# A change to a kernel

A Trainium2 kernel in Tile for eight cores. Each change is traced through the code before it is run; then its result is given, and at the end why.

## The inputs

From the reference program:

~~~python
kernel_name = 'mk_prb_d1_jaxref_r8_ba71ea'
~~~

The reference program's inputs, by name, type and shape, before any split over the cores:

~~~text
L0_attn_x: bfloat16 [4, 512, 256]
L0_attn_pre_norm_w: bfloat16 [256]
L0_attn_w_a: bfloat16 [256, 256]
L0_attn_w_i: bfloat16 [256, 256]
L0_attn_w_v: bfloat16 [256, 256]
L0_attn_out_proj_w: bfloat16 [256, 256]
L0_attn_decay_bias: bfloat16 [256]
L0_attn_ffn_norm_w: bfloat16 [256]
L0_attn_w_gate_up: bfloat16 [256, 2048]
L0_attn_w_down: bfloat16 [1024, 256]
L0_ffn_w_router: bfloat16 [256, 8]
L0_ffn_w_fc: bfloat16 [8, 256, 256]
L0_ffn_w_proj: bfloat16 [8, 256, 256]
~~~

## The kernel

This version passes the check below.

~~~python
import concourse.bass as bass
import concourse.tile as tile
from concourse import mybir
from concourse.libnrt import PhysicalAddress, get_dma_mask_from_physical, logical_to_physical_core_id
BF = mybir.dt.bfloat16
F32 = mybir.dt.float32
ALU = mybir.AluOpType
ACTF = mybir.ActivationFunctionType
ET = mybir.EngineType
HELD = mybir.DependencyInfo(mybir.DependencyClass.Sync, mybir.DependencyReason.DATA)
def input_shard_spec():
    return {"L0_attn_x": (("core_a", "core_b"), "hbm", None)}
def kernel(tc, ins, outs):
    nc = tc.nc
    out = outs[0]
    x = ins["L0_attn_x"].rearrange("b (t p) c -> p (b t) c", p=128)
    groups = [list(range(8))]
    V, A, G, T = nc.vector, nc.scalar, nc.gpsimd, nc.tensor
    with (
        tc.sbuf_pool(name="w", bufs=1) as wp,
        tc.sbuf_pool(name="s", bufs=1) as sp,
        tc.sbuf_pool(name="r", bufs=8) as rp,
        tc.psum_pool(name="ps", bufs=6) as pp,
        tc.psum_pool(name="acc", bufs=1) as accp,
        tc.manual_schedule(engines={ET.PE, ET.DVE, ET.Activation}),
    ):
        def ps(dt=F32):
            if dt == F32:
                return pp.tile([128, 2, 256], F32, name="ps")
            return pp.tile([128, 4, 256], BF, name="ps")
        def sb(shape, dt, name):
            return sp.tile(shape, dt, name=name)
        x_sb = sb([128, 2, 256], BF, "x_sb")
        nc.sync.dma_start(x_sb[:], x)
        wr = wp.tile([128, 2, 8], BF, name="wr")
        vecs = sb([128, 3, 2], BF, "vecs")
        w_aiv = wp.tile([128, 3, 2, 256], BF, name="w_aiv")
        def ld_vec(n, name):
            with nc.allow_non_contiguous_dma("small vectors"):
                nc.sync.dma_start(vecs[:, n, :], ins[name].rearrange("(k p) -> p k", p=128))
        with nc.allow_non_contiguous_dma("small vectors"):
            nc.scalar.dma_start(wr[:], ins["L0_ffn_w_router"].rearrange("(k p) e -> p k e", p=128))
        for j, n in ((0, "L0_attn_w_a"), (1, "L0_attn_w_i"), (2, "L0_attn_w_v")):
            if j == 1:
                ld_vec(0, "L0_attn_pre_norm_w")
            if j == 2:
                ld_vec(1, "L0_attn_decay_bias")
            nc.sync.dma_start(w_aiv[:, j, :, :], ins[n].rearrange("(k p) d -> p k d", p=128))
        wfc = [wp.tile([128, 2, 2, 256], BF, name=f"wfc{q}") for q in range(4)]
        wpj = [wp.tile([128, 2, 2, 256], BF, name=f"wpj{q}") for q in range(4)]
        wo = wp.tile([128, 2, 256], BF, name="wo")
        wgu = [wp.tile([128, 2, 2, 512], BF, name=f"wgu{h}") for h in range(2)]
        wd = wp.tile([128, 8, 256], BF, name="wd")
        def ld_fc(q):
            nc.sync.dma_start(wfc[q][:], ins["L0_ffn_w_fc"][2 * q : 2 * q + 2].rearrange("e (k p) d -> p e k d", p=128))
        def ld_pj(q):
            nc.sync.dma_start(wpj[q][:], ins["L0_ffn_w_proj"][2 * q : 2 * q + 2].rearrange("e (k p) d -> p e k d", p=128))
        ld_fc(0); ld_fc(1); ld_fc(2); ld_pj(0); ld_fc(3)
        nc.sync.dma_start(wo[:], ins["L0_attn_out_proj_w"].rearrange("(k p) d -> p k d", p=128))
        ld_pj(1); ld_pj(2); ld_pj(3)
        ld_vec(2, "L0_attn_ffn_norm_w")
        gu = ins["L0_attn_w_gate_up"].rearrange("(k p) (g h c) -> p k g h c", p=128, g=2, h=2)
        def ld_gu(h, after=None):
            for k in range(2):
                for g in range(2):
                    ld = nc.sync.dma_start(wgu[h][:, k, g], gu[:, k, g, h, :])
                    if after is not None:
                        tc.add_manual_dep(ld.ins, after.ins.name, HELD)
        ld_gu(0)
        dm = sb([128, 512], BF, "dm")
        V.memset(dm[:], 0.0)
        tiny = sb([128, 8], F32, "tiny")
        V.memset(tiny[:], 0.5)
        ones = sb([128, 128], BF, "ones")
        G.memset(ones[:], 1.0)
        ident = sb([128, 128], BF, "ident")
        G.affine_select(out=ident[:], in_=ones[:], compare_op=ALU.is_equal, fill=0.0, base=0, pattern=[[-1, 128]], channel_multiplier=1)
        eps5 = sb([128, 1], F32, "eps5")
        G.memset(eps5[:], 1e-5)
        eps11 = sb([128, 1], F32, "eps11")
        G.memset(eps11[:], 1e-11)
        eps6 = sb([128, 1], F32, "eps6")
        G.memset(eps6[:], 1e-6)
        onef = sb([128, 1], F32, "onef")
        G.memset(onef[:], 1.0)
        d1 = sb([128, 512], F32, "d1")
        G.memset(d1[:], 0.0)
        states = sb([128, 8, 2], F32, "states")
        qx = sb([128, 2, 4], F32, "qx")
        G.memset(qx[:], 1e-10)
        pick = sb([128, 16], F32, "pick")
        G.memset(pick[:], 0.0)
        vf = sb([128, 3, 2], F32, "vf")
        A.activation(tiny[:, 0:1], tiny[:, 1:2], ACTF.Sqrt)
        def dummy(n, cols=512):
            p = ps()
            for _ in range(n):
                T.matmul(p[:].rearrange("p m n -> p (m n)")[:, 0:cols], dm[:, 0:128], dm[:, 0:cols], start=True, stop=True)
        dummy(5)
        pid = G.partition_id()
        idx = nc.s_assert_within(G.snap(pid + 8 - 9 * (pid % 2)), 0, 14)
        G.memset(pick[:, bass.ds(idx, 1)], 1.0)
        mv = sb([128, 2, 2], F32, "mv")
        sts = [sb([128, 6], F32, f"st{t}") for t in range(2)]
        for t in range(2):
            V.bn_stats(sts[t][:], x_sb[:, t, :])
        for t in range(2):
            V.bn_aggr(mv[:, t, :], sts[t][:])
        sd = sb([128, 2, 2], F32, "sd")
        rg = sb([128, 2, 2], F32, "rg")
        def transposes(src, pt=None, ts=range(2)):
            pt = ps(BF) if pt is None else pt
            for t in ts:
                for k in range(2):
                    T.transpose(pt[:, k, t * 128 : t * 128 + 128], src[:, t, k * 128 : k * 128 + 128], ident[:])
            return pt
        ptx = transposes(x_sb)
        xT = sb([128, 2, 256], BF, "xT")
        dummy(2)
        V.tensor_copy(xT[:], ptx[:, 0:2, :])
        A.activation(sd[:, 1, :], mv[:, :, 1], ACTF.Sqrt, bias=eps11[:], scale=1.0 + 1e-6)
        A.activation(sd[:, 0, :], mv[:, :, 1], ACTF.Sqrt, bias=eps5[:])
        A.activation(tiny[:, 2:3], tiny[:, 1:2], ACTF.Sigmoid)
        V.reciprocal(rg[:, 1, :], sd[:, 1, :])
        V.tensor_copy(vf[:, 0:2], vecs[:, 0:2])
        hb = sb([128, 2, 256], BF, "hb")
        xnb = sb([128, 2, 256], BF, "xnb")
        for t in range(2):
            V.tensor_scalar(hb[:, t, :], x_sb[:, t, :], mv[:, t, 0:1], rg[:, 1, t : t + 1], ALU.subtract, ALU.mult)
        pth = transposes(hb, ts=(0,))
        transposes(hb, pth, (1,))
        pl = ps()[:].rearrange("p m n -> p (m n)")
        for t in range(2):
            for k in range(2):
                T.matmul(pl[:, 8 * t : 8 * t + 8], xT[:, k, t * 128 : t * 128 + 128], wr[:, k, :], start=(k == 0), stop=(k == 1))
        for k in range(2):
            T.matmul(pl[:, 16:24], ones[:], wr[:, k, :], start=(k == 0), stop=(k == 1))
        hT = sb([128, 2, 256], BF, "hT")
        V.reciprocal(rg[:, 0, :], sd[:, 0, :])
        V.tensor_scalar(xnb[:, 0, :], x_sb[:, 0, :], mv[:, 0, 0:1], rg[:, 0, 0:1], ALU.subtract, ALU.mult)
        V.tensor_scalar(hT[:, 0, :], pth[:, 0, :], vf[:, 0, 0:1], None, ALU.mult)
        A.activation(hT[:, 1, :], pth[:, 1, :], ACTF.Copy, scale=vf[:, 0, 1:2])
        V.tensor_scalar(xnb[:, 1, :], x_sb[:, 1, :], mv[:, 1, 0:1], rg[:, 0, 1:2], ALU.subtract, ALU.mult)
        nmean = sb([128, 2], F32, "nmean")
        G.tensor_scalar(nmean[:], mv[:, :, 0], -1.0, None, ALU.mult)
        lr = sb([128, 3, 8], F32, "lr")
        A.copy(lr[:], pl[:, 0:24].rearrange("p (a e) -> p a e", e=8))
        lg = sb([128, 2, 8], F32, "lg")
        lg2 = sb([128, 2, 8], F32, "lg2")
        top = sb([128, 2, 8], F32, "top")
        dv = sb([128, 2], F32, "dv")
        w12 = sb([128, 3, 2], F32, "w12")
        wt = sb([128, 2, 8], BF, "wt")
        for t in range(2):
            G.tensor_scalar(lg2[:, t, :], lr[:, 2, :], nmean[:, t : t + 1], None, ALU.mult)
        G.tensor_add(lg[:], lg2[:], lr[:, 0:2, :])
        def proj(j):
            p = ps()
            for m in range(2):
                for k in range(2):
                    T.matmul(p[:, m, :], w_aiv[:, j, k, m * 128 : m * 128 + 128], hT[:, k, :], start=(k == 0), stop=(k == 1))
            return p
        pa = proj(0)
        pi = proj(1)
        pxn = transposes(xnb)
        pv = proj(2)
        xnT = sb([128, 2, 256], BF, "xnT")
        ig = sb([128, 512], F32, "ig")
        a = sb([128, 512], F32, "a")
        ac = sb([128, 512], F32, "ac")
        sq = sb([128, 512], F32, "sq")
        msl = [slice(0, 256), slice(256, 512)]
        for m in range(2):
            A.activation(a[:, msl[m]], pa[:, m, :], ACTF.Sigmoid, bias=vf[:, 1, m : m + 1])
        for m in range(2):
            V.tensor_scalar(ac[:, msl[m]], a[:, msl[m]], 1e-10, 1.0, ALU.max, ALU.min)
        for t in range(2):
            V.max(top[:, t, :], lg[:, t, :])
        G.tensor_mul(sq[:, msl[0]], a[:, msl[0]], a[:, msl[0]])
        G.tensor_sub(dv[:], top[:, :, 0], top[:, :, 1])
        G.tensor_mul(dv[:], dv[:], rg[:, 0, :])
        G.tensor_mul(sq[:, msl[1]], a[:, msl[1]], a[:, msl[1]])
        A.activation(ig[:], pi[:].rearrange("p m n -> p (m n)"), ACTF.Sigmoid)
        A.copy(xnT[:], pxn[:, 0:2, :])
        A.activation(w12[:, 0, :], dv[:], ACTF.Sigmoid)
        A.activation(tiny[:, 3:4], tiny[:, 1:2], ACTF.Sqrt)
        iv = sb([128, 512], F32, "iv")
        w1 = sb([128, 512], F32, "w1")
        u2 = sb([128, 512], F32, "u2")
        s = sb([128, 512], F32, "s")
        yl = sb([128, 2, 256], BF, "yl")
        mine = sb([128, 2], F32, "mine")
        G.tensor_scalar(w12[:, 1, :], w12[:, 0, :], -1.0, 1.0, ALU.mult, ALU.add)
        G.tensor_sub(w12[:, 2, :], w12[:, 0, :], w12[:, 1, :])
        for t in range(2):
            G.tensor_scalar(lg2[:, t, :], lg[:, t, :], top[:, t, 1:2], w12[:, 1, t : t + 1], ALU.is_ge, ALU.mult)
            G.tensor_scalar(lg[:, t, :], lg[:, t, :], top[:, t, 0:1], w12[:, 2, t : t + 1], ALU.is_ge, ALU.mult)
        G.tensor_add(wt[:], lg[:], lg2[:])
        d1v = d1[:].rearrange("p (c q) -> p c q", q=64)[:, :, 0]
        acv = ac[:].rearrange("p (c q) -> p c q", q=64)[:, :, 0]
        cp = sb([128, 512], F32, "cp")
        V.tensor_scalar(d1v, acv, 1e10, None, ALU.mult)
        for m in range(2):
            V.tensor_tensor_scan(cp[:, msl[m]], ac[:, msl[m]], d1[:, msl[m]], 0.0, ALU.mult, ALU.max)
        for m in range(2):
            V.tensor_mul(iv[:, msl[m]], ig[:, msl[m]], pv[:, m, :])
        for m in range(2):
            V.scalar_tensor_tensor(w1[:, msl[m]], cp[:, msl[m]], 1.0, iv[:, msl[m]], ALU.min, ALU.mult)
        A.activation(s[:, msl[0]], sq[:, msl[0]], ACTF.Sqrt, bias=onef[:], scale=-1.0)
        A.activation(s[:, msl[1]], sq[:, msl[1]], ACTF.Sqrt, bias=onef[:], scale=-1.0)
        for m in range(2):
            V.scalar_tensor_tensor(u2[:, msl[m]], s[:, msl[m]], 1e-4, w1[:, msl[m]], ALU.max, ALU.mult)
        for m in range(2):
            V.tensor_tensor_scan(yl[:, m, :], ac[:, msl[m]], u2[:, msl[m]], 0.0, ALU.mult, ALU.add)
        sent = V.tensor_copy(mine[:], yl[:, :, 255])
        r = [None] * 8
        rw = [None] * 8
        hw = [None] * 8
        wB = [None] * 4
        acc = [accp.tile([128, 256], F32, name=f"acc{t}") for t in range(2)]
        def fc(e):
            q, j = divmod(e, 2)
            ph = ps()
            for m in range(2):
                for k in range(2):
                    T.matmul(ph[:, m, :], wfc[q][:, j, k, m * 128 : m * 128 + 128], xnT[:, k, :], start=(k == 0), stop=(k == 1))
            r[e] = rp.tile([128, 2, 256], BF, name="r")
            A.activation(r[e][:], ph[:], ACTF.Relu)
        def wb(q):
            pw = ps()
            for e in range(2):
                for t in range(2):
                    T.matmul(pw[:, e, t * 128 : t * 128 + 128], wt[:, t, 2 * q + e : 2 * q + e + 1].to_broadcast([128, 128]), ident[:], start=True, stop=True)
            wB[q] = sb([128, 2, 256], BF, f"wB{q}")
            A.copy(wB[q][:], pw[:])
        def rmul(e, eng):
            q, j = divmod(e, 2)
            rw[e] = rp.tile([128, 2, 256], BF, name="rw")
            eng.tensor_mul(rw[e][:], r[e][:], wB[q][:, j, :].unsqueeze(1).to_broadcast([128, 2, 256]))
        def hmul(e):
            hw[e] = rp.tile([128, 2, 256], BF, name="hw")
            V.tensor_mul(hw[e][:], rw[e][:], r[e][:])
        def pj(e, ts=range(2)):
            q, j = divmod(e, 2)
            for t in ts:
                for k in range(2):
                    T.matmul(acc[t][:], hw[e][:, k, t * 128 : t * 128 + 128], wpj[q][:, j, k, :], start=(e == 0 and k == 0), stop=False, skip_group_check=True)
        fc(0); wb(0); fc(1); fc(2); wb(1); fc(3)
        cpe = cp[:].rearrange("p (m j q) -> p m j q", m=2, q=64)
        tot = sb([128, 2, 4], F32, "tot")
        G.tensor_scalar(tot[:], cpe[:, :, :, 63], 1e-10, None, ALU.mult)
        for j in range(1, 4):
            G.tensor_mul(qx[:, :, j], qx[:, :, j - 1], tot[:, :, j - 1])
        P = sb([128, 2, 256], BF, "P")
        for m in range(2):
            G.tensor_mul(P[:, m, :].rearrange("p (j q) -> p j q", q=64), cpe[:, m], qx[:, m, :].unsqueeze(2).to_broadcast([128, 4, 64]))
        with tc.collective(replica_groups=groups, shared_outs=[states[:]], sems=1) as cc:
            (recv,) = cc.sems
            inc = cc.remote_dma_broadcast_einops(states[:], mine[:], remote_sem=recv, repeat="R p f -> S p R f")
            cc.wait_inc(recv, inc, acquire=[states[:]])
        ld_gu(1, sent)
        for q in range(2):
            ld = nc.sync.dma_start(wd[:, 4 * q : 4 * q + 4], ins["L0_attn_w_down"][512 * q : 512 * q + 512].rearrange("(k p) d -> p k d", p=128))
            tc.add_manual_dep(ld.ins, sent.ins.name, HELD)
        po = [ps() for _ in range(2)]
        def out_proj(t, y, start):
            for k in range(2):
                T.matmul(po[t][:, 0, :], y[:, k, tk[t]], wo[:, k, :], start=(start and k == 0), stop=(not start and k == 1), skip_group_check=True)
        tk = [slice(0, 128), slice(128, 256)]
        for t in range(2):
            out_proj(t, yl, True)
        fc(4); wb(2); fc(5)
        rmul(2, G); rmul(3, G)
        rmul(0, V); rmul(1, V); hmul(0)
        s_in = sb([128, 2], F32, "s_in")
        jk = sb([128, 2, 8], F32, "jk")
        yc = sb([128, 2, 256], BF, "yc")
        for m in range(2):
            V.scalar_tensor_tensor(jk[:, m], states[:, :, m], 1.0, pick[:, 0:8], ALU.mult, ALU.mult, accum_out=s_in[:, m : m + 1])
        x1 = sb([128, 2, 256], F32, "x1")
        h2 = sb([128, 2, 256], BF, "h2")
        h2T = sb([128, 2, 256], BF, "h2T")
        xf = sb([128, 2, 256], F32, "xf")
        ssq = sb([128, 2], F32, "ssq")
        junk = sb([128, 2, 256], BF, "junk")
        r2 = sb([128, 2], F32, "r2")
        for t in range(2):
            for m in range(2):
                V.tensor_scalar(yc[:, m, tk[t]], P[:, m, tk[t]], s_in[:, m : m + 1], None, ALU.mult)
            out_proj(t, yc, False)
        hmul(1)
        pj(0); pj(1)
        for t in range(2):
            V.tensor_add(x1[:, t, :], po[t][:, 0, :], xnb[:, t, :])
            A.activation(junk[:, t, :], x1[:, t, :], ACTF.Square, accum_out=ssq[:, t : t + 1])
            A.activation(ssq[:, t : t + 1], ssq[:, t : t + 1], ACTF.Sqrt, bias=eps6[:], scale=1.0 / 256)
        A.activation(tiny[:, 4:5], tiny[:, 1:2], ACTF.Silu)
        rmul(4, G); rmul(5, G)
        hmul(2)
        pj(2)
        V.tensor_copy(vf[:, 2], vecs[:, 2])
        def norm2(t):
            V.reciprocal(r2[:, t : t + 1], ssq[:, t : t + 1])
            V.tensor_scalar(h2[:, t, :], x1[:, t, :], r2[:, t : t + 1], None, ALU.mult)
            pt2 = transposes(h2, ps(BF), (t,))
            hmul(3 + t)
            for k in range(2):
                V.tensor_scalar(h2T[:, k, tk[t]], pt2[:, k, tk[t]], vf[:, 2, k : k + 1], None, ALU.mult)
        norm2(0)
        acts = [[None] * 2 for _ in range(2)]
        def gate_up(t, h, mid=None):
            pg, pu = ps(), ps()
            for g, p in ((0, pg), (1, pu)):
                p = p[:].rearrange("p m n -> p (m n)")
                for f in range(4):
                    for k in range(2):
                        T.matmul(p[:, f * 128 : f * 128 + 128], wgu[h][:, k, g, f * 128 : f * 128 + 128], h2T[:, k, tk[t]], start=(k == 0), stop=(k == 1))
            if mid is not None:
                mid()
            sl_ = rp.tile([128, 512], BF, name="silu")
            A.activation(sl_[:], pg[:].rearrange("p m n -> p (m n)"), ACTF.Silu)
            acts[t][h] = sb([128, 512], BF, f"act{t}{h}")
            V.tensor_mul(acts[t][h][:], sl_[:], pu[:].rearrange("p m n -> p (m n)"))
        def down(t, fs=range(8)):
            for f in fs:
                T.matmul(acc[t][:], acts[t][f // 4][:, (f % 4) * 128 : (f % 4) * 128 + 128], wd[:, f, :], start=False, stop=(f == 7), skip_group_check=True)
        every = [sb([128, 7, 256], BF, f"every{t}") for t in range(2)]
        fin = [sb([128, 256], BF, f"fin{t}") for t in range(2)]
        def finish(t):
            V.tensor_add(fin[t][:], acc[t][:], xf[:, t, :])
        gate_up(0, 0, lambda: norm2(1))
        hmul(5)
        fc(6); wb(3); fc(7)
        rmul(6, G); rmul(7, G)
        G.tensor_add(xf[:], x1[:], x_sb[:])
        pj(3)
        gate_up(0, 1)
        pj(4); pj(5)
        gate_up(1, 0)
        hmul(6); hmul(7)
        pj(6, (0,)); pj(7, (0,))
        down(0)
        finish(0)
        gate_up(1, 1)
        pj(6, (1,)); pj(7, (1,))
        down(1)
        finish(1)
        outv = out.rearrange("b (h t p) c -> p t (b h) c", h=2, t=2)
        with tc.collective(replica_groups=groups, shared_outs=[every[0][:], every[1][:]], sems=2, stream="out") as cc:
            recv = cc.sems
            for arm in tc.SwitchCoreId([ET.Pool, ET.SP], n=128):
                rank = arm.logical % 8
                phys = [logical_to_physical_core_id(arm.logical - rank + r, arm.node_id_4) for r in range(8)]
                masks = [get_dma_mask_from_physical(p, phys[0]) for p in phys]
                if rank == 0:
                    cc.wait_entry_barrier(synchronizes=[every[0][:], every[1][:]])
                    for t in range(2):
                        nc.sync.dma_start(outv[:, t, 0], fin[t][:])
                        cc.wait_inc(recv[t], sum(m.bit_count() for m in masks[1:]), acquire=[every[t][:]])
                        nc.sync.dma_start(outv[:, t, 1:8], every[t][:])
                else:
                    pa = PhysicalAddress.from_phys(phys[0], node_id=arm.node_id_4)
                    for t in range(2):
                        cc.remote_dma(every[t][:, rank - 1, :], fin[t][:], remote_sem=recv[t], pid=pa.pnc, routing_id=pa.rid, dma_engine_mask=masks[rank])
~~~

## The check

Each version is built for the chip and then run in the instruction-level simulator with its race detector on. The run must end, and the outputs must be finite and agree with the reference within bounds. A version can fail by a data race, a semaphore race, a deadlock, NaN or inf, wrong values, a read of memory that it has not written, or a refusal by the build. The simulator fills memory that was never written with NaN and refuses most reads of bytes that still belong to an earlier tile. Tile gives a tile its slot at its first write; tiles of one tag take their slots in the order in which the code first writes them, while other ready work may be reordered; a deadlock over slots is found when the kernel is built.

## Change 1, to the kernel above

~~~diff
--- before.py
+++ after.py
@@ -1,3 +1,4 @@
+from contextlib import ExitStack
 import concourse.bass as bass
 import concourse.tile as tile
 from concourse import mybir
@@ -22,7 +23,8 @@
         tc.sbuf_pool(name="r", bufs=8) as rp,
         tc.psum_pool(name="ps", bufs=6) as pp,
         tc.psum_pool(name="acc", bufs=1) as accp,
-        tc.manual_schedule(engines={ET.PE, ET.DVE, ET.Activation}),
+        ExitStack() as es,
+        tc.manual_schedule(engines={ET.PE, ET.DVE, ET.Activation, ET.Pool}),
     ):
         def ps(dt=F32):
             if dt == F32:
@@ -67,6 +69,9 @@
                     if after is not None:
                         tc.add_manual_dep(ld.ins, after.ins.name, HELD)
         ld_gu(0)
+        states = sb([128, 8, 2], F32, "states")
+        every = [sb([128, 7, 256], BF, f"every{t}") for t in range(2)]
+        cc = es.enter_context(tc.collective(replica_groups=groups, shared_outs=[states[:], every[0][:], every[1][:]], sems=3))
         dm = sb([128, 512], BF, "dm")
         V.memset(dm[:], 0.0)
         tiny = sb([128, 8], F32, "tiny")
@@ -85,7 +90,6 @@
         G.memset(onef[:], 1.0)
         d1 = sb([128, 512], F32, "d1")
         G.memset(d1[:], 0.0)
-        states = sb([128, 8, 2], F32, "states")
         qx = sb([128, 2, 4], F32, "qx")
         G.memset(qx[:], 1e-10)
         pick = sb([128, 16], F32, "pick")
@@ -100,6 +104,7 @@
         pid = G.partition_id()
         idx = nc.s_assert_within(G.snap(pid + 8 - 9 * (pid % 2)), 0, 14)
         G.memset(pick[:, bass.ds(idx, 1)], 1.0)
+        tk = [slice(0, 128), slice(128, 256)]
         mv = sb([128, 2, 2], F32, "mv")
         sts = [sb([128, 6], F32, f"st{t}") for t in range(2)]
         for t in range(2):
@@ -122,13 +127,15 @@
         A.activation(sd[:, 0, :], mv[:, :, 1], ACTF.Sqrt, bias=eps5[:])
         A.activation(tiny[:, 2:3], tiny[:, 1:2], ACTF.Sigmoid)
         V.reciprocal(rg[:, 1, :], sd[:, 1, :])
-        V.tensor_copy(vf[:, 0:2], vecs[:, 0:2])
         hb = sb([128, 2, 256], BF, "hb")
         xnb = sb([128, 2, 256], BF, "xnb")
         for t in range(2):
             V.tensor_scalar(hb[:, t, :], x_sb[:, t, :], mv[:, t, 0:1], rg[:, 1, t : t + 1], ALU.subtract, ALU.mult)
-        pth = transposes(hb, ts=(0,))
-        transposes(hb, pth, (1,))
+        V.tensor_copy(vf[:, 0:2], vecs[:, 0:2])
+        pth = [ps(BF) for _ in range(2)]
+        for t in range(2):
+            for k in range(2):
+                T.transpose(pth[k][:, 0, tk[t]], hb[:, t, k * 128 : k * 128 + 128], ident[:])
         pl = ps()[:].rearrange("p m n -> p (m n)")
         for t in range(2):
             for k in range(2):
@@ -138,22 +145,23 @@
         hT = sb([128, 2, 256], BF, "hT")
         V.reciprocal(rg[:, 0, :], sd[:, 0, :])
         V.tensor_scalar(xnb[:, 0, :], x_sb[:, 0, :], mv[:, 0, 0:1], rg[:, 0, 0:1], ALU.subtract, ALU.mult)
-        V.tensor_scalar(hT[:, 0, :], pth[:, 0, :], vf[:, 0, 0:1], None, ALU.mult)
-        A.activation(hT[:, 1, :], pth[:, 1, :], ACTF.Copy, scale=vf[:, 0, 1:2])
+        V.tensor_scalar(hT[:, 0, :], pth[0][:, 0, :], vf[:, 0, 0:1], None, ALU.mult)
+        A.activation(hT[:, 1, :], pth[1][:, 0, :], ACTF.Copy, scale=vf[:, 0, 1:2])
         V.tensor_scalar(xnb[:, 1, :], x_sb[:, 1, :], mv[:, 1, 0:1], rg[:, 0, 1:2], ALU.subtract, ALU.mult)
         nmean = sb([128, 2], F32, "nmean")
         G.tensor_scalar(nmean[:], mv[:, :, 0], -1.0, None, ALU.mult)
         lr = sb([128, 3, 8], F32, "lr")
         A.copy(lr[:], pl[:, 0:24].rearrange("p (a e) -> p a e", e=8))
         lg = sb([128, 2, 8], F32, "lg")
-        lg2 = sb([128, 2, 8], F32, "lg2")
         top = sb([128, 2, 8], F32, "top")
-        dv = sb([128, 2], F32, "dv")
-        w12 = sb([128, 3, 2], F32, "w12")
+        ge = sb([128, 2, 2, 8], F32, "ge")
+        dv = sb([128, 2, 2], F32, "dv")
+        w12 = sb([128, 2, 2], F32, "w12")
         wt = sb([128, 2, 8], BF, "wt")
-        for t in range(2):
-            G.tensor_scalar(lg2[:, t, :], lr[:, 2, :], nmean[:, t : t + 1], None, ALU.mult)
-        G.tensor_add(lg[:], lg2[:], lr[:, 0:2, :])
+        mb = nmean[:].unsqueeze(2).to_broadcast([128, 2, 8])
+        cb = lr[:, 2:3, :].to_broadcast([128, 2, 8])
+        G.tensor_mul(lg[:], cb, mb)
+        G.tensor_add(lg[:], lg[:], lr[:, 0:2, :])
         def proj(j):
             p = ps()
             for m in range(2):
@@ -172,17 +180,24 @@
         msl = [slice(0, 256), slice(256, 512)]
         for m in range(2):
             A.activation(a[:, msl[m]], pa[:, m, :], ACTF.Sigmoid, bias=vf[:, 1, m : m + 1])
-        for m in range(2):
-            V.tensor_scalar(ac[:, msl[m]], a[:, msl[m]], 1e-10, 1.0, ALU.max, ALU.min)
+        V.tensor_scalar(ac[:, msl[0]], a[:, msl[0]], 1e-10, 1.0, ALU.max, ALU.min)
         for t in range(2):
             V.max(top[:, t, :], lg[:, t, :])
-        G.tensor_mul(sq[:, msl[0]], a[:, msl[0]], a[:, msl[0]])
-        G.tensor_sub(dv[:], top[:, :, 0], top[:, :, 1])
-        G.tensor_mul(dv[:], dv[:], rg[:, 0, :])
-        G.tensor_mul(sq[:, msl[1]], a[:, msl[1]], a[:, msl[1]])
+        V.tensor_scalar(ac[:, msl[1]], a[:, msl[1]], 1e-10, 1.0, ALU.max, ALU.min)
+        for j in range(2):
+            V.tensor_tensor(ge[:, j], lg[:], top[:, :, j : j + 1].to_broadcast([128, 2, 8]), ALU.is_ge)
+        G.tensor_sub(dv[:, 0, :], top[:, :, 0], top[:, :, 1])
+        G.tensor_sub(dv[:, 1, :], top[:, :, 1], top[:, :, 0])
+        G.tensor_mul(dv[:], dv[:], rg[:, 0:1, :].to_broadcast([128, 2, 2]))
         A.activation(ig[:], pi[:].rearrange("p m n -> p (m n)"), ACTF.Sigmoid)
         A.copy(xnT[:], pxn[:, 0:2, :])
-        A.activation(w12[:, 0, :], dv[:], ACTF.Sigmoid)
+        A.activation(w12[:], dv[:], ACTF.Sigmoid)
+        G.tensor_sub(ge[:, 1], ge[:, 1], ge[:, 0])
+        G.tensor_mul(sq[:, msl[0]], a[:, msl[0]], a[:, msl[0]])
+        for j in range(2):
+            G.tensor_mul(ge[:, j], ge[:, j], w12[:, j, :].unsqueeze(2).to_broadcast([128, 2, 8]))
+        G.tensor_add(wt[:], ge[:, 0], ge[:, 1])
+        G.tensor_mul(sq[:, msl[1]], a[:, msl[1]], a[:, msl[1]])
         A.activation(tiny[:, 3:4], tiny[:, 1:2], ACTF.Sqrt)
         iv = sb([128, 512], F32, "iv")
         w1 = sb([128, 512], F32, "w1")
@@ -190,12 +205,6 @@
         s = sb([128, 512], F32, "s")
         yl = sb([128, 2, 256], BF, "yl")
         mine = sb([128, 2], F32, "mine")
-        G.tensor_scalar(w12[:, 1, :], w12[:, 0, :], -1.0, 1.0, ALU.mult, ALU.add)
-        G.tensor_sub(w12[:, 2, :], w12[:, 0, :], w12[:, 1, :])
-        for t in range(2):
-            G.tensor_scalar(lg2[:, t, :], lg[:, t, :], top[:, t, 1:2], w12[:, 1, t : t + 1], ALU.is_ge, ALU.mult)
-            G.tensor_scalar(lg[:, t, :], lg[:, t, :], top[:, t, 0:1], w12[:, 2, t : t + 1], ALU.is_ge, ALU.mult)
-        G.tensor_add(wt[:], lg[:], lg2[:])
         d1v = d1[:].rearrange("p (c q) -> p c q", q=64)[:, :, 0]
         acv = ac[:].rearrange("p (c q) -> p c q", q=64)[:, :, 0]
         cp = sb([128, 512], F32, "cp")
@@ -245,7 +254,7 @@
             for t in ts:
                 for k in range(2):
                     T.matmul(acc[t][:], hw[e][:, k, t * 128 : t * 128 + 128], wpj[q][:, j, k, :], start=(e == 0 and k == 0), stop=False, skip_group_check=True)
-        fc(0); wb(0); fc(1); fc(2); wb(1); fc(3)
+        fc(0); wb(0); fc(1); wb(1); fc(2); fc(3)
         cpe = cp[:].rearrange("p (m j q) -> p m j q", m=2, q=64)
         tot = sb([128, 2, 4], F32, "tot")
         G.tensor_scalar(tot[:], cpe[:, :, :, 63], 1e-10, None, ALU.mult)
@@ -254,10 +263,8 @@
         P = sb([128, 2, 256], BF, "P")
         for m in range(2):
             G.tensor_mul(P[:, m, :].rearrange("p (j q) -> p j q", q=64), cpe[:, m], qx[:, m, :].unsqueeze(2).to_broadcast([128, 4, 64]))
-        with tc.collective(replica_groups=groups, shared_outs=[states[:]], sems=1) as cc:
-            (recv,) = cc.sems
-            inc = cc.remote_dma_broadcast_einops(states[:], mine[:], remote_sem=recv, repeat="R p f -> S p R f")
-            cc.wait_inc(recv, inc, acquire=[states[:]])
+        inc = cc.remote_dma_broadcast_einops(states[:], mine[:], remote_sem=cc.sems[2], repeat="R p f -> S p R f")
+        cc.wait_inc(cc.sems[2], inc, acquire=[states[:]])
         ld_gu(1, sent)
         for q in range(2):
             ld = nc.sync.dma_start(wd[:, 4 * q : 4 * q + 4], ins["L0_attn_w_down"][512 * q : 512 * q + 512].rearrange("(k p) d -> p k d", p=128))
@@ -266,12 +273,10 @@
         def out_proj(t, y, start):
             for k in range(2):
                 T.matmul(po[t][:, 0, :], y[:, k, tk[t]], wo[:, k, :], start=(start and k == 0), stop=(not start and k == 1), skip_group_check=True)
-        tk = [slice(0, 128), slice(128, 256)]
         for t in range(2):
             out_proj(t, yl, True)
-        fc(4); wb(2); fc(5)
-        rmul(2, G); rmul(3, G)
-        rmul(0, V); rmul(1, V); hmul(0)
+        rmul(0, V)
+        rmul(2, G)
         s_in = sb([128, 2], F32, "s_in")
         jk = sb([128, 2, 8], F32, "jk")
         yc = sb([128, 2, 256], BF, "yc")
@@ -288,22 +293,23 @@
             for m in range(2):
                 V.tensor_scalar(yc[:, m, tk[t]], P[:, m, tk[t]], s_in[:, m : m + 1], None, ALU.mult)
             out_proj(t, yc, False)
-        hmul(1)
-        pj(0); pj(1)
+        wb(2); fc(4)
+        V.tensor_copy(vf[:, 2], vecs[:, 2])
+        hmul(0)
         for t in range(2):
             V.tensor_add(x1[:, t, :], po[t][:, 0, :], xnb[:, t, :])
             A.activation(junk[:, t, :], x1[:, t, :], ACTF.Square, accum_out=ssq[:, t : t + 1])
             A.activation(ssq[:, t : t + 1], ssq[:, t : t + 1], ACTF.Sqrt, bias=eps6[:], scale=1.0 / 256)
+        pj(0)
+        fc(5)
+        rmul(1, V)
         A.activation(tiny[:, 4:5], tiny[:, 1:2], ACTF.Silu)
-        rmul(4, G); rmul(5, G)
-        hmul(2)
-        pj(2)
-        V.tensor_copy(vf[:, 2], vecs[:, 2])
+        rmul(3, G); rmul(4, G)
         def norm2(t):
             V.reciprocal(r2[:, t : t + 1], ssq[:, t : t + 1])
             V.tensor_scalar(h2[:, t, :], x1[:, t, :], r2[:, t : t + 1], None, ALU.mult)
             pt2 = transposes(h2, ps(BF), (t,))
-            hmul(3 + t)
+            hmul(1 + t)
             for k in range(2):
                 V.tensor_scalar(h2T[:, k, tk[t]], pt2[:, k, tk[t]], vf[:, 2, k : k + 1], None, ALU.mult)
         norm2(0)
@@ -324,18 +330,18 @@
         def down(t, fs=range(8)):
             for f in fs:
                 T.matmul(acc[t][:], acts[t][f // 4][:, (f % 4) * 128 : (f % 4) * 128 + 128], wd[:, f, :], start=False, stop=(f == 7), skip_group_check=True)
-        every = [sb([128, 7, 256], BF, f"every{t}") for t in range(2)]
         fin = [sb([128, 256], BF, f"fin{t}") for t in range(2)]
         def finish(t):
             V.tensor_add(fin[t][:], acc[t][:], xf[:, t, :])
         gate_up(0, 0, lambda: norm2(1))
-        hmul(5)
+        pj(1); pj(2)
+        hmul(3)
         fc(6); wb(3); fc(7)
-        rmul(6, G); rmul(7, G)
+        rmul(5, G); rmul(6, G); rmul(7, G)
         G.tensor_add(xf[:], x1[:], x_sb[:])
-        pj(3)
         gate_up(0, 1)
-        pj(4); pj(5)
+        hmul(4); hmul(5)
+        pj(3); pj(4); pj(5)
         gate_up(1, 0)
         hmul(6); hmul(7)
         pj(6, (0,)); pj(7, (0,))
@@ -346,19 +352,18 @@
         down(1)
         finish(1)
         outv = out.rearrange("b (h t p) c -> p t (b h) c", h=2, t=2)
-        with tc.collective(replica_groups=groups, shared_outs=[every[0][:], every[1][:]], sems=2, stream="out") as cc:
-            recv = cc.sems
-            for arm in tc.SwitchCoreId([ET.Pool, ET.SP], n=128):
-                rank = arm.logical % 8
-                phys = [logical_to_physical_core_id(arm.logical - rank + r, arm.node_id_4) for r in range(8)]
-                masks = [get_dma_mask_from_physical(p, phys[0]) for p in phys]
-                if rank == 0:
-                    cc.wait_entry_barrier(synchronizes=[every[0][:], every[1][:]])
-                    for t in range(2):
-                        nc.sync.dma_start(outv[:, t, 0], fin[t][:])
-                        cc.wait_inc(recv[t], sum(m.bit_count() for m in masks[1:]), acquire=[every[t][:]])
-                        nc.sync.dma_start(outv[:, t, 1:8], every[t][:])
-                else:
-                    pa = PhysicalAddress.from_phys(phys[0], node_id=arm.node_id_4)
-                    for t in range(2):
-                        cc.remote_dma(every[t][:, rank - 1, :], fin[t][:], remote_sem=recv[t], pid=pa.pnc, routing_id=pa.rid, dma_engine_mask=masks[rank])
+        recv = cc.sems
+        for arm in tc.SwitchCoreId([ET.Pool, ET.SP], n=128):
+            rank = arm.logical % 8
+            phys = [logical_to_physical_core_id(arm.logical - rank + r, arm.node_id_4) for r in range(8)]
+            masks = [get_dma_mask_from_physical(p, phys[0]) for p in phys]
+            if rank == 0:
+                cc.wait_entry_barrier(synchronizes=[every[0][:], every[1][:]])
+                for t in range(2):
+                    nc.sync.dma_start(outv[:, t, 0], fin[t][:])
+                    cc.wait_inc(recv[t], sum(m.bit_count() for m in masks[1:]), acquire=[every[t][:]])
+                    nc.sync.dma_start(outv[:, t, 1:8], every[t][:])
+            else:
+                pa = PhysicalAddress.from_phys(phys[0], node_id=arm.node_id_4)
+                for t in range(2):
+                    cc.remote_dma(every[t][:, rank - 1, :], fin[t][:], remote_sem=recv[t], pid=pa.pnc, routing_id=pa.rid, dma_engine_mask=masks[rank])
~~~

### Trace

1. Hunks in order.
- Import of `ExitStack`. `es` is entered before `tc.manual_schedule`, whose engine set gains `ET.Pool`.
- `states` and `every` are allocated early. One collective `cc` is opened with three shared outputs and `sems=3`.
- The late `states` is removed; `tk` moves up.
- The `vf[:, 0:2]` copy moves behind `hb`. `pth` becomes two `ps` tiles, one per k, and the `hT` reads follow.
- Router: `lg2` goes and `ge` [128,2,2,8] comes. `dv` and `w12` become [128,2,2]. Broadcasts, comparisons and weights are rewritten; `ac` and `sq` are interleaved with them.
- `wb(1)` moves before `fc(2)`. The states exchange uses `cc.sems[2]`.
- `fc`, `wb`, `rmul`, `hmul` and `pj` for e = 0..5 are reordered; `vf[:, 2]` moves.
- The late `every` goes. The output exchange uses `cc.sems` 0 and 1 of the one collective.

2. Names. Does anything read `lg2`, the old `w12[:, 2, :]`, or `pth[:, ...]`? Both `lg2` writers and readers are deleted. `w12` is read only as `w12[:, j, :]`, j = 0,1. The `pth` readers are `pth[0][:, 0, :]` and `pth[1][:, 0, :]`. `tk` is defined before the transposes use it. `every` and `states` exist before the collective. Every name resolves.

3. Split transposes. `T.transpose(pth[k][:, 0, tk[t]], hb[:, t, k*128...], ident)`: for t=0, k=0, columns 0..127 of bank 0; for t=1, k=1, columns 128..255 of the other bank. All four 128-column blocks are written before being read. Each run starts at byte 0 or 256 with an even count, so by the Trainium skill's PSUM page each bf16 element lands at its own address. The transpose overwrites and clears only bits, so the t=1 write leaves the t=0 data. VectorE reads bank k=0 and ScalarE bank k=1, so those two readers no longer share a bank. No fault here.

4. `vf` move. The writer `V.tensor_copy(vf[:, 0:2], vecs[:, 0:2])` still precedes `hT[:, 0, :]` on VectorE, and ScalarE's `scale=vf[:, 0, 1:2]` is traced later, so it carries a dependency. `vf[:, 2]` is copied before `norm2(0)` reads it. Covered.

5. Router values. `lg` = c·(−mean), then plus `lr[:, 0:2, :]`: cb repeats lr row 2 over t, and mb repeats nmean over e; both are [128,2,8]. This equals the old sum. `V.max` gives top per t. `ge[:,0]` = lg ≥ top0 (one expert), `ge[:,1]` = lg ≥ top1 (two experts). After `G.tensor_sub(ge[:, 1], ge[:, 1], ge[:, 0])` only the second remains. `dv[:,0]` = top0−top1 and `dv[:,1]` is its negative, both scaled by `rg[:, 0:1, :]` over t. `w12[:, j, t]` = sigmoid of these, so w1 and 1−w1. `wt` = ge0·w1 + ge1·w2. The old form put w2 on both and added w1−w2 on the first: the same weights. Values hold.

6. Operand rules. The Pool operands lg, lr, nmean, top, ge, dv, w12, rg, a, sq and wt are all SBUF; `lr` was copied from PSUM by ScalarE. `V.tensor_tensor` takes two SBUF inputs, both starting at partition 0, so the quadrant hazard is absent. The GPSIMD page warns that successive Pool instructions are not a barrier between cores; these act within each partition, and Tile orders them by semaphore anyway.

7. Does Pool in written order make a cycle around the router? Pool: lg → dv → ge1 sub → sq0 → ge·w12 → wt → sq1. VectorE: ac0, max (needs lg), ac1, ge, then scans. ScalarE: lr, a0, a1, ig, xnT, w12 (needs dv), then s0, s1 (need sq0, sq1). lg needs lr only; dv needs max; w12 needs dv; wt needs w12. PE needs wt first at wb(0), after fc(0). VectorE's u2 needs s1, which needs sq1, whose Pool predecessors need only w12 and ge. Acyclic.

8. Around the exchange. Pool: tot, qx, P, broadcast (needs `mine`), wait, then `rmul(2, G)`. Can VectorE need a later Pool product before `mine`? `rmul(0, V)` needs r0 and wB0 from ScalarE; s_in needs the exchange. rw2 is first needed by `hmul(2)` in `norm2(1)`. Each core sends before it waits for the arrivals, so that wait cannot make the cores hold each other here.

9. PSUM slots, six of tag `ps`. First writes: 1 dummy, 2 ptx, 3 dummy, 4 and 5 pth, 6 pl, 7 pa, 8 pi, 9 pxn, 10 pv, 11 ph0, 12 pw0, 13 ph1, 14 pw1, 15 ph2, 16 ph3, 17 and 18 po, 19 pw2, 20 ph4, 21 ph5, 22 pt2, 23 pg, 24 pu, 25 pt2. Tile 11 needs an early slot such as pth's, freed by hT; tile 12 needs pl's, freed by lr; 13 pa; 14 pi; 15 pxn; 16 pv, freed by iv on VectorE, which does not depend on ph3. 17 and 18 wait on ScalarE reading ph0 and pw0. At 19–21, po0 and po1 stay live until x1, and the other four slots turn over through ScalarE. Is ph5's ScalarE reader stuck? It sits behind the Squares, which need x1, which needs the `yc` matmuls, issued earlier on PE. At 25, pg, pu and pt2 are live, three of six. Two `acc` banks bring the sum to eight. No slot cycle.

10. FFN order. hw0 uses rw0; rw1 comes before `hmul(1)` in `norm2(0)`; `hmul(2)` needs Pool's rw2. `pj(1); pj(2)` follow both. wb(2) precedes rw4, rw5; wb(3) precedes rw6, rw7. Tags r, rw and hw have eight tiles each in eight slots. `start` in `pj` remains at e=0, k=0, first in each acc bank; `pj(0)` still leads. Every expert enters once per t before `down`. The sums are complete.

11. Collective. Semaphore 2 counts only the states broadcast, while 0 and 1 count only the two output halves, so no wait can be met by another transfer's increments. `every` is written only by peers, so announcing it early exposes no local write. Rank 0 calls `cc.wait_entry_barrier` after the broadcast of the same collective; how a second wait on that barrier is lowered is not in the printed lines. Likewise `es` closes after `manual_schedule`, so the collective's exit lies outside it; the printed code shows no rule against that.

12. Space: `lg2` leaves, while `ge` adds 128 bytes per partition and `dv` and `w12` change by a few; `every` merely moves. Growth is small.

13. Weighing: no data fault, cycle or illegal operand was found. The riskiest new access is the peers' write into `every` under the collective opened at the start. It is closed by `cc.wait_inc(recv[t], ..., acquire=[every[t][:]])` on its own semaphore and by the absence of any local writer. The forecast is a pass, with remaining doubt on the merged collective's barrier and exit, where a hang or a refusal would be the likeliest failure.

Verdict before the run: it passes the check (chance of passing: 69 in 100).

### Result

The version passed the check.

## Why change 1 passed

A near version read memory that it had not written, or went out of bounds:

~~~text
concourse.bass_interp.WorkerFailure: Worker process crashed during simulation: 1 (exit code 1), 2 (exit code 1), 3 (exit code 1), 4 (exit code 1), 5 (exit code 1), 6 (exit code 1), 7 (exit code 1), 8 (exit code 1)
Worker 1 raised RuntimeError: Attempt to read data for sbuf tensor w12_265 (id: 52) accessed memory that's uninitialized
(The other workers' errors are in this exception's `raised`, and on stderr.)
~~~

From that version to this one:

~~~diff
--- before.py
+++ after.py
@@ -190,4 +190,7 @@
         G.tensor_sub(dv[:, 1, :], top[:, :, 1], top[:, :, 0])
         G.tensor_mul(dv[:], dv[:], rg[:, 0:1, :].to_broadcast([128, 2, 2]))
+        A.activation(ig[:], pi[:].rearrange("p m n -> p (m n)"), ACTF.Sigmoid)
+        A.copy(xnT[:], pxn[:, 0:2, :])
+        A.activation(w12[:], dv[:], ACTF.Sigmoid)
         G.tensor_sub(ge[:, 1], ge[:, 1], ge[:, 0])
         G.tensor_mul(sq[:, msl[0]], a[:, msl[0]], a[:, msl[0]])
@@ -196,7 +199,4 @@
         G.tensor_add(wt[:], ge[:, 0], ge[:, 1])
         G.tensor_mul(sq[:, msl[1]], a[:, msl[1]], a[:, msl[1]])
-        A.activation(ig[:], pi[:].rearrange("p m n -> p (m n)"), ACTF.Sigmoid)
-        A.copy(xnT[:], pxn[:, 0:2, :])
-        A.activation(w12[:], dv[:], ACTF.Sigmoid)
         A.activation(tiny[:, 3:4], tiny[:, 1:2], ACTF.Sqrt)
         iv = sb([128, 512], F32, "iv")
~~~

`w12` is where this could most easily have broken. It has one writer, `A.activation(w12[:], dv[:], ACTF.Sigmoid)`, and its only readers are the two `G.tensor_mul(ge[:, j], ge[:, j], w12[:, j, :].unsqueeze(2)...)` on another engine. In the passing version the Sigmoid stands before that loop. Tile records the write first, makes the Pool reads depend on it, and `wt` then gets finite weights.

The near version had `ig`, the `xnT` copy and the Sigmoid after `sq[:, msl[1]]`, so the multiply preceded the write in the code. Dependencies are taken from access history in traced order. The read therefore had no earlier writer, and the later write could only be ordered behind it. The message agrees: "Attempt to read data for sbuf tensor w12_265 ... accessed memory that's uninitialized". The deciding rule, first write before first read in code order, follows from the code and the message. A different engine does not excuse it.

Elsewhere `pth`, `vf`, `ge` and `every` are written before they are read. Each `cc.wait_inc` acquires exactly the buffers its own semaphore covers.

The trace in hindsight. The forecast was right. Step 7 decided most of it: it lists `w12` as needing `dv` and `wt` as needing `w12`, but it never says that the Sigmoid stands before the multiply in the code, and step 13 names `every` as the riskiest access instead.
Step 7: "lg needs lr only" is false; `mb` also needs `nmean`. "Pool predecessors need only w12 and ge" is false; `sq[:, msl[0]]` reads `a`.
Step 8: "broadcast (needs `mine`), wait, then" is false; `cc.wait_inc` by default executes nothing on Pool, and later users of `states` wait.
The merged collective's barrier and exit, left open in step 11, are settled for the simulator; on a chip, not run.

To carry over. When a rewrite moves a cross-engine chain inside one block, check for each small tile that the line writing it stands before the first line reading it, because dependencies follow the order in which the code is traced.
